# A change to a kernel

A Trainium2 kernel in Tile for eight cores. Each change is traced through the code before it is run; then its result is given, and at the end why.

## The inputs

From the reference program:

~~~python
kernel_name = 'mk_prb_d1_jaxref_r8_1775c2'
~~~

The reference program's inputs, by name, type and shape, before any split over the cores:

~~~text
L0_attn_hidden_states: bfloat16 [8, 256, 128]
L0_attn_Wq: bfloat16 [128, 128]
L0_attn_Wf: bfloat16 [128, 128]
L0_attn_Wi: bfloat16 [128, 128]
L0_attn_g_weight: bfloat16 [128]
L0_attn_Wo: bfloat16 [128, 128]
L0_ffn_centroids: bfloat16 [8, 128]
L0_ffn_Wp: bfloat16 [128, 128]
L0_ffn_bp: bfloat16 [128]
L0_ffn_W1: bfloat16 [8, 128, 512]
L0_ffn_b1: bfloat16 [8, 512]
L0_ffn_W2: bfloat16 [8, 512, 128]
L0_ffn_b2: bfloat16 [8, 128]
~~~

## The kernel

This version passes the check below.

~~~python
import concourse.bass as bass
import concourse.tile as tile
from concourse import mybir
from concourse.libnrt import (
    PhysicalAddress,
    get_dma_mask_from_physical,
    logical_to_physical_core_id,
)
F32 = mybir.dt.float32
F16 = mybir.dt.float16
BF16 = mybir.dt.bfloat16
U32 = mybir.dt.uint32
ALU = mybir.AluOpType
ACT = mybir.ActivationFunctionType
ENG = mybir.EngineType
H = 8
DK = 16
D = 128
T = 256
E = 8
F = 512
PE_BIAS = (0, 1, 2)
NTOK = 12
def input_shard_spec():
    return {"L0_attn_hidden_states": (("core_a", "core_b", "hbm"), None, None)}
def kernel(tc: tile.TileContext, ins: dict, outs: list) -> None:
    nc = tc.nc
    out = outs[0]
    x_d = ins["L0_attn_hidden_states"]
    V, S, P, PE, SP = nc.vector, nc.scalar, nc.gpsimd, nc.tensor, nc.sync
    with (
        tc.sbuf_pool(name="const", bufs=1) as cp,
        tc.sbuf_pool(name="work", bufs=1) as wp,
        tc.psum_pool(name="ph", bufs=2) as php,
        tc.psum_pool(name="py", bufs=2) as pyp,
        tc.psum_pool(name="pd", bufs=3) as pdp,
        tc.psum_pool(name="po", bufs=1) as pop,
        tc.manual_schedule(engines={ENG.PE, ENG.Activation, ENG.DVE, ENG.Pool, ENG.SP}),
    ):
        x = cp.tile([128, 2, D], BF16, name="x")
        wf = cp.tile([D, D], BF16, name="wf")
        wq = cp.tile([D, D], BF16, name="wq")
        wi = cp.tile([D, D], BF16, name="wi")
        wo = cp.tile([D, D], BF16, name="wo")
        wpj = cp.tile([D, D], BF16, name="wpj")
        gw = cp.tile([D, 1], BF16, name="gw")
        bp = cp.tile([D, 1], BF16, name="bp")
        cen = cp.tile([128, D], BF16, name="cen")
        b1r = cp.tile([128, F], BF16, name="b1r")
        otk = cp.tile([128, 2, H, DK], BF16, name="otk")
        b1c = cp.tile([128, E, 4], BF16, name="b1c")
        b2 = cp.tile([128, 2, D], BF16, name="b2")
        w1 = cp.tile([D, E, F], BF16, name="w1")
        w2 = cp.tile([128, E, 4, D], BF16, name="w2")
        land = cp.tile([128, 8, 2 * D], BF16, name="land")
        onesf = cp.tile([128, 128], F32, name="onesf")
        onesb = cp.tile([128, 1], BF16, name="onesb")
        identf = cp.tile([128, 128], F32, name="identf")
        identb = cp.tile([128, 128], BF16, name="identb")
        iden16 = cp.tile([128, 128], F16, name="iden16")
        bo = cp.tile([128, H], BF16, name="bo")
        bow = cp.tile([128, H, DK], BF16, name="bow")
        zb = cp.tile([128, 144], BF16, name="zb")
        pwn = cp.tile([128, 2], F32, name="pwn")
        pwh = cp.tile([128, 4], F32, name="pwh")
        epst = cp.tile([128, 1], F32, name="epst")
        iot = cp.tile([128, E], U32, name="iot")
        xT = cp.tile([D, T + 1], F16, name="xT")
        dx = cp.tile([D, T], F16, name="dx")
        wie = cp.tile([D, DK, H, DK], BF16, name="wie")
        dum = cp.tile([128, 512], BF16, name="dum")
        scr = cp.tile([128, 2], F32, name="scr")
        combp = wp.tile([128, 128], F32, name="combp")
        w1v = ins["L0_ffn_W1"].rearrange("e d f -> d e f")
        w2v = ins["L0_ffn_W2"].rearrange("e (p j) d -> p e j d", j=4)
        SP.dma_start(out=x[:], in_=x_d[0].rearrange("(p i) d -> p i d", i=2))
        V.memset(cen[:].bitcast(U32), 0)
        S.dma_start(out=cen[0:E, :], in_=ins["L0_ffn_centroids"][:, :])
        SP.dma_start(out=wi[:], in_=ins["L0_attn_Wi"][:, :])
        S.dma_start(out=wf[:], in_=ins["L0_attn_Wf"][:, :])
        V.memset(dum[:].bitcast(U32), 0)
        V.memset(epst[:], 1e-5)
        V.memset(xT[:, 0:1], 0.0)
        V.memset(b1r[:].bitcast(U32), 0)
        V.memset(land[:].bitcast(F32), 0.0)
        V.memset(onesb[:], 1.0)
        SP.dma_start(out=wpj[:], in_=ins["L0_ffn_Wp"][:, :])
        SP.dma_start(out=wq[:], in_=ins["L0_attn_Wq"][:, :])
        SP.dma_start(out=bp[:], in_=ins["L0_ffn_bp"][:].rearrange("(p o) -> p o", o=1))
        SP.dma_start(out=w1[:, 0:1], in_=w1v[:, 0:1])
        SP.dma_start(out=b1r[0:E, :], in_=ins["L0_ffn_b1"][:, :])
        SP.dma_start(out=w2[:, 0:1], in_=w2v[:, 0:1])
        SP.dma_start(out=b1c[:], in_=ins["L0_ffn_b1"].rearrange("e (p j) -> p e j", j=4))
        SP.dma_start(out=w1[:, 1:3], in_=w1v[:, 1:3])
        SP.dma_start(out=w2[:, 1:3], in_=w2v[:, 1:3])
        SP.dma_start(out=w1[:, 3:5], in_=w1v[:, 3:5])
        SP.dma_start(out=w2[:, 3:5], in_=w2v[:, 3:5])
        SP.dma_start(out=gw[:], in_=ins["L0_attn_g_weight"][:].rearrange("(p o) -> p o", o=1))
        SP.dma_start(out=w1[:, 5:8], in_=w1v[:, 5:8])
        SP.dma_start(out=wo[:], in_=ins["L0_attn_Wo"][:, :])
        SP.dma_start(out=w2[:, 5:8], in_=w2v[:, 5:8])
        P.memset(onesf[:], 1.0)
        P.affine_select(out=identf[:], in_=onesf[:], pattern=[[-1, 128]], compare_op=ALU.is_equal,
                        fill=0.0, base=0, channel_multiplier=1)
        P.tensor_copy(iden16[:], identf[:])
        P.tensor_copy(identb[:], identf[:])
        P.memset(pwn[:], -0.5)
        P.memset(pwh[:], 0.5)
        P.memset(zb[:], 0.0)
        P.memset(bo[:], 0.125)
        P.affine_select(out=bo[:], in_=bo[:], pattern=[[-DK, H]], compare_op=ALU.is_ge,
                        fill=0.0, base=0, channel_multiplier=1)
        P.affine_select(out=bo[:], in_=bo[:], pattern=[[DK, H]], compare_op=ALU.is_ge,
                        fill=0.0, base=DK - 1, channel_multiplier=-1)
        P.iota(iot[:], pattern=[[1, E]], base=0, channel_multiplier=0)
        P.memset(b2[:].bitcast(U32), 0)
        P.memset(combp[:], 0.0)
        P.memset(otk[:], 0.0)
        for i in range(2):
            SP.dma_start(out=b2[8 * i : 8 * i + 8, i], in_=ins["L0_ffn_b2"][:, :])
        S.activation(scr[:, 0:1], epst[:], ACT.Sqrt)
        warm = php.tile([128, 512], F32, name="warm", tag="h")
        for _ in range(8):
            PE.matmul(warm[:], lhsT=dum[:, 0:128], rhs=dum[:], start=True, stop=True)
        cj = wp.tile([128, D], F16, name="cj")
        cs = wp.tile([128, 1], F32, name="cs")
        cm_ = wp.tile([128, 1], F32, name="cm_")
        ci = wp.tile([128, 1], F32, name="ci")
        csq = wp.tile([128, D], BF16, name="csq")
        wiv = wi[:].rearrange("d (h j) -> d j h", j=DK)
        def widen(c, eng):
            dst = wie[:, 4 * c : 4 * c + 4]
            src = wiv[:, 4 * c : 4 * c + 4].unsqueeze(3).to_broadcast([D, 4, H, DK])
            eng.tensor_copy(dst, src)
        st = wp.tile([128, 2, 6], F32, name="st")
        mv = wp.tile([128, 2, 2], F32, name="mv")
        for i in range(2):
            V.bn_stats(out=st[:, i], in_=x[:, i])
        for i in range(2):
            V.bn_aggr(out=mv[:, i], in_=st[:, i])
        V.scalar_tensor_tensor(csq[:], in0=cen[:], scalar=1.0, in1=cen[:], op0=ALU.mult, op1=ALU.mult,
                               accum_out=cs[:])
        P.tensor_scalar(cm_[:], cs[:], 1e-14, None, op0=ALU.max)
        P.tensor_tensor(ci[:], cm_[:], pwn[:, 0:1], op=ALU.pow)
        P.tensor_scalar(ci[:], ci[:], 0.95, 1.0, op0=ALU.mult, op1=ALU.min)
        widen(0, P)
        P.tensor_scalar(cj[:], cen[:], ci[:], None, op0=ALU.mult)
        widen(1, P)
        P.tensor_copy(zb[:, 15:143:DK], bo[:])
        P.tensor_copy(bow[:], bo[:].unsqueeze(2).to_broadcast([128, H, DK]))
        widen(2, P)
        widen(3, P)
        sd = wp.tile([128, 2], F32, name="sd")
        rstd = wp.tile([128, 2], F32, name="rstd")
        S.activation(sd[:], mv[:, :, 1], ACT.Sqrt, bias=epst[:])
        S.activation(scr[:, 1:2], epst[:], ACT.Gelu)
        V.reciprocal(rstd[:], sd[:])
        xn = wp.tile([128, 2, D], F16, name="xn")
        for i in range(2):
            V.tensor_scalar(xn[:, i], x[:, i], mv[:, i, 0:1], rstd[:, i : i + 1],
                            op0=ALU.subtract, op1=ALU.mult)
        xtp = [pop.tile([D, 128], F16, name="xtp0", tag="o"), pyp.tile([D, 128], F16, name="xtp1", tag="y")]
        for i in range(2):
            PE.transpose(xtp[i][:], xn[:, i], iden16[:])
        rps = pdp.tile([128, 3, 16], F32, name="rps", tag="d")
        PE.matmul(rps[:, 2, 0:8], lhsT=cs[:].to_broadcast([128, 128]), rhs=identf[:, 0:8], start=True, stop=True)
        xTt = xT[:, 1 : T + 1]
        V.tensor_copy(xT[:, 1 : T + 1 : 2], xtp[0][:])
        S.activation(xT[:, 2 : T + 1 : 2], xtp[1][:], ACT.Copy)
        fps = pdp.tile([128, T], F32, name="fps", tag="d")
        PE.matmul(fps[:], lhsT=wf[:], rhs=xTt, start=True, stop=True)
        V.tensor_tensor(dx[:], xT[:, 0:T], xTt, op=ALU.subtract)
        xp = pyp.tile([D, T], F32, name="xp", tag="y")
        PE.matmul(xp[:], lhsT=wpj[:], rhs=xTt, start=True, stop=True)
        qps = pyp.tile([128, T], F32, name="qps", tag="y")
        PE.matmul(qps[:], lhsT=wq[:], rhs=xTt, start=True, stop=True)
        tf = wp.tile([128, T], F32, name="tf")
        a = wp.tile([128, T], F32, name="a")
        tq = wp.tile([128, T], F32, name="tq")
        q = wp.tile([128, T], BF16, name="q")
        bpf = wp.tile([D, 1], F32, name="bpf")
        xps = wp.tile([D, T], F16, name="xps")
        xpq = wp.tile([D, T], BF16, name="xpq")
        dtiles = {}
        def dpair(j2):
            dps = pdp.tile([128, 2, T], F32, name="dps", tag="d")
            for jj in range(2):
                PE.matmul(dps[:, jj], lhsT=wie[:, 2 * j2 + jj].rearrange("d h k -> d (h k)"), rhs=dx[:],
                          start=True, stop=True)
            dtiles[j2] = dps
        us = wp.tile([128, DK, T], BF16, name="us")
        qus = wp.tile([128, DK, T], BF16, name="qus")
        def scan(j):
            V.tensor_tensor_scan(us[:, j], dtiles[j // 2][:, j % 2], a[:], 0.0, op0=ALU.add, op1=ALU.mult)
        def qmul(j, eng, n=1):
            if n == 1:
                eng.tensor_tensor(qus[:, j], us[:, j], q[:], op=ALU.mult)
            else:
                eng.tensor_tensor(qus[:, j : j + n], us[:, j : j + n],
                                  q[:].unsqueeze(1).to_broadcast([128, n, T]), op=ALU.mult)
        hps_of = {}
        hs = wp.tile([128, 2 * E, 2, T], BF16, name="hs")
        def mm1(n):
            e, h2 = divmod(n, 2)
            hps = php.tile([128, 2, T], F32, name="hps", tag="h")
            for k in range(2):
                j = 2 * h2 + k
                if e in PE_BIAS:
                    PE.matmul(hps[:, k], lhsT=b1r[:, j::4], rhs=identb[:, e : e + 1].to_broadcast([128, T]),
                              start=True, stop=False)
                PE.matmul(hps[:, k], lhsT=w1[:, e, j::4], rhs=xTt, start=e not in PE_BIAS, stop=True)
            hps_of[n] = hps
        def gelu(n):
            e, h2 = divmod(n, 2)
            if e in PE_BIAS:
                S.activation(hs[:, n], hps_of[n][:], ACT.Gelu)
            else:
                for k in range(2):
                    S.activation(hs[:, n, k], hps_of[n][:, k], ACT.Gelu,
                                 bias=b1f[:, e, 2 * h2 + k : 2 * h2 + k + 1])
        yps = {}
        def mm2(n):
            e, h2 = divmod(n, 2)
            g = e // 2
            if n % 4 == 0:
                yps[g] = pyp.tile([128, 2, 2, D], F32, name="yps", tag="y")
            for i in range(2):
                for k in range(2):
                    PE.matmul(yps[g][:, e % 2, i], lhsT=hs[:, n, k, i::2], rhs=w2[:, e, 2 * h2 + k],
                              start=(n % 4 == 0 and i == 0 and k == 0),
                              stop=(n % 4 == 3 and i == 1 and k == 1), skip_group_check=True)
        def red(j):
            if j < NTOK:
                for i in range(2):
                    PE.matmul(otok[:, i, :, j], lhsT=qus[:, j, i::2], rhs=bo[:], start=True, stop=True)
            else:
                PE.matmul(ops, lhsT=zb[:, 15 - j : 143 - j], rhs=qus[:, j], start=False, stop=(j == DK - 1),
                          skip_group_check=True)
        yc = wp.tile([128, E // 2, 2, 2, D], BF16, name="yc")
        def combine(g, eng):
            if eng is S:
                for e2 in range(2):
                    for i in range(2):
                        S.activation(yc[:, g, e2, i], yps[g][:, e2, i], ACT.Copy,
                                     scale=comb[:, i, 2 * g + e2 : 2 * g + e2 + 1])
            else:
                eng.tensor_tensor(yc[:, g], yps[g][:],
                                  comb[:, :, 2 * g : 2 * g + 2].rearrange("p i e -> p e i").unsqueeze(3)
                                  .to_broadcast([128, 2, 2, D]), op=ALU.mult)
        def gather(g):
            for e2 in range(2):
                PE.matmul(rest_ps, lhsT=identb[:],
                          rhs=yc[:, g, e2].rearrange("p i d -> p (i d)"), start=False,
                          stop=(g == 3 and e2 == 1), skip_group_check=True)
        rt = wp.tile([128, 2, 9], F32, name="rt")
        ss = wp.tile([128, 2], F32, name="ss")
        sm = wp.tile([128, 2], F32, name="sm")
        xn2 = wp.tile([128, 2], F32, name="xn2")
        omx = wp.tile([128, 2], F32, name="omx")
        cn2 = wp.tile([128, E], F32, name="cn2")
        omc = wp.tile([128, E], F32, name="omc")
        base = wp.tile([128, 2, E], F32, name="base")
        df = wp.tile([128, 2, E], F32, name="df")
        dn = wp.tile([128, 2, E], F32, name="dn")
        na = wp.tile([128, 2, E], F32, name="na")
        mx = wp.tile([128, 2, 8], F32, name="mx")
        mi = wp.tile([128, 2, 8], U32, name="mi")
        ar = wp.tile([128, 2, 2], F32, name="ar")
        zm = wp.tile([128, 2, 2], F32, name="zm")
        z = wp.tile([128, 2, 2], F32, name="z")
        rc = wp.tile([128, 2], F32, name="rc")
        tw = wp.tile([128, 2, 2], F32, name="tw")
        cm = wp.tile([128, 2, 2, E], F32, name="cm")
        comb = combp[:, 0:16].rearrange("p (i e) -> p i e", i=2)
        cT = wp.tile([D, E], F16, name="cT")
        b1f = wp.tile([128, E, 4], F32, name="b1f")
        gwf = wp.tile([D, 1], F32, name="gwf")
        wog = wp.tile([D, D], BF16, name="wog")
        qv = wp.tile([128, T], BF16, name="qv")
        S.activation(bpf[:], bp[:], ACT.Copy)
        S.activation(tf[:], fps[:], ACT.Tanh, scale=0.5)
        S.activation(xps[:], xp[:], ACT.Identity, bias=bpf[:])
        S.activation(xpq[:], xp[:], ACT.Square, bias=bpf[:])
        V.tensor_scalar(cn2[:], rps[:, 2, 0:8], 0.9025, None, op0=ALU.min)
        V.tensor_scalar(omc[:], rps[:, 2, 0:8], 0.9025, 1.0, op0=ALU.min, op1=ALU.subtract)
        V.tensor_scalar(a[:], tf[:], 0.5, 0.5, op0=ALU.mult, op1=ALU.add)
        dpair(0)
        mm1(0)
        ctp = pdp.tile([D, 128], F16, name="ctp", tag="d")
        PE.transpose(ctp[:], cj[:], iden16[:])
        S.activation(cT[:], ctp[:, 0:E], ACT.Copy)
        S.activation(tq[:], qps[:], ACT.Tanh, scale=0.5)
        for i in range(2):
            PE.matmul(rps[:, i, 0:1], lhsT=xpq[:, i::2], rhs=onesb[:], start=True, stop=True)
        for i in range(2):
            PE.matmul(rps[:, i, 1:9], lhsT=xps[:, i::2], rhs=cT[:], start=True, stop=True)
        mm1(1)
        dpair(1)
        scan(0)
        gelu(0)
        V.tensor_scalar(ss[:], rps[:, 0:2, 0], 1e-14, None, op0=ALU.max)
        V.tensor_scalar(xn2[:], rps[:, 0:2, 0], 0.9025, None, op0=ALU.min)
        V.tensor_copy(rt[:, :, 0:8], rps[:, 0:2, 1:9])
        P.tensor_tensor(sm[:], ss[:], pwn[:], op=ALU.pow)
        P.tensor_scalar(sm[:], sm[:], -1.9, -2.0, op0=ALU.mult, op1=ALU.max)
        P.tensor_tensor(df[:], rt[:, :, 0:8], sm[:].unsqueeze(2).to_broadcast([128, 2, E]), op=ALU.mult)
        scan(1)
        gelu(1)
        V.scalar_tensor_tensor(dn[:], in0=xn2[:].unsqueeze(2).to_broadcast([128, 2, E]), scalar=1.0,
                               in1=omc[:].unsqueeze(1).to_broadcast([128, 2, E]), op0=ALU.subtract, op1=ALU.mult)
        V.tensor_tensor(base[:], xn2[:].unsqueeze(2).to_broadcast([128, 2, E]),
                        cn2[:].unsqueeze(1).to_broadcast([128, 2, E]), op=ALU.add)
        V.tensor_scalar(dn[:], dn[:], 1e-7, None, op0=ALU.add)
        V.scalar_tensor_tensor(q[:], in0=tq[:], scalar=1.0, in1=qps[:], op0=ALU.add, op1=ALU.mult)
        V.reciprocal(dn[:], dn[:])
        P.tensor_tensor(df[:], df[:], base[:], op=ALU.add)
        P.tensor_tensor(df[:], df[:], dn[:], op=ALU.mult)
        P.tensor_scalar(na[:], df[:], 5e-8, -2.0, op0=ALU.max, op1=ALU.mult)
        mm1(2)
        scan(2)
        gelu(2)
        dpair(2)
        mm1(3)
        mm2(0)
        vq = pop.tile([128, 2, T], F32, name="vq", tag="o")
        PE.matmul(vq[:, 0], lhsT=wi[:], rhs=xTt, start=True, stop=True)
        PE.matmul(vq[:, 1], lhsT=bow[:].rearrange("p h k -> p (h k)"), rhs=q[:], start=True, stop=True)
        vsb = wp.tile([128, T], F32, name="vsb")
        P.tensor_copy(b1f[:], b1c[:])
        qmul(0, P)
        scan(3)
        for i in range(2):
            V.max(out=mx[:, i], in_=na[:, i])
        V.scalar_tensor_tensor(zm[:], in0=mx[:, :, 0:2], scalar=-2.0, in1=mx[:, :, 0:2], op0=ALU.add, op1=ALU.mult)
        P.tensor_scalar(ar[:], mx[:, :, 0:2], -1.0, 1.0, op0=ALU.mult, op1=ALU.add)
        P.tensor_tensor(z[:], zm[:], pwh[:].rearrange("p (a b) -> p a b", a=2), op=ALU.pow)
        gelu(3)
        S.activation(vsb[:], vq[:, 0], ACT.Copy)
        mm1(4)
        mm2(1)
        scan(4)
        V.tensor_tensor(qv[:], vq[:, 1], vsb[:], op=ALU.mult)
        otok = pop.tile([128, 2, H, DK], F32, name="otok", tag="o")
        P.tensor_tensor(z[:], z[:], ar[:], op=ALU.add)
        gelu(4)
        dpair(3)
        mm1(5)
        mm2(2)
        scan(5)
        V.reciprocal(rc[:], z[:, :, 1])
        V.max_index(out=mi[:, 0], in_max=mx[:, 0], in_values=na[:, 0])
        V.tensor_tensor(rc[:], rc[:], z[:, :, 0], op=ALU.mult)
        V.max_index(out=mi[:, 1], in_max=mx[:, 1], in_values=na[:, 1])
        V.tensor_scalar(tw[:, :, 0], rc[:], 1.0, None, op0=ALU.add)
        V.tensor_tensor(cm[:], iot[:].unsqueeze(1).unsqueeze(1).to_broadcast([128, 2, 2, E]),
                        mi[:, :, 0:2].unsqueeze(3).to_broadcast([128, 2, 2, E]), op=ALU.is_equal)
        V.reciprocal(tw[:, :, 0], tw[:, :, 0])
        P.tensor_copy(gwf[:], gw[:])
        gelu(5)
        mm1(6)
        mm2(3)
        scan(6)
        V.tensor_tensor(tw[:, :, 1], rc[:], tw[:, :, 0], op=ALU.mult)
        gelu(6)
        for j in range(1, 7):
            qmul(j, P)
        dpair(4)
        mm1(7)
        mm2(4)
        red(0)
        scan(7)
        V.tensor_tensor(cm[:], cm[:], tw[:].unsqueeze(3).to_broadcast([128, 2, 2, E]), op=ALU.mult)
        qmul(7, P)
        gelu(7)
        mm1(8)
        mm2(5)
        scan(8)
        V.tensor_tensor(comb, cm[:, :, 0], cm[:, :, 1], op=ALU.add)
        qmul(8, P)
        gelu(8)
        combine(0, S)
        dpair(5)
        mm1(9)
        mm2(6)
        red(1)
        scan(9)
        qmul(9, P)
        gelu(9)
        mm1(10)
        mm2(7)
        red(2)
        scan(10)
        qmul(10, P)
        gelu(10)
        dpair(6)
        mm1(11)
        red(3)
        mm2(8)
        scan(11)
        combine(1, V)
        qmul(11, P)
        gelu(11)
        S.activation(wog[:], wo[:], ACT.Copy, scale=gwf[:])
        mm1(12)
        mm2(9)
        red(4)
        scan(12)
        qmul(12, P)
        gelu(12)
        dpair(7)
        mm1(13)
        mm2(10)
        red(5)
        rest_t = pdp.tile([128, T], F32, name="rest_ps", tag="d")
        rest_ps = rest_t[:]
        PE.matmul(rest_ps, lhsT=identb[:], rhs=x[:].rearrange("p i d -> p (i d)"),
                  start=True, stop=False, skip_group_check=True)
        gather(0)
        scan(13)
        gelu(13)
        mm1(14)
        mm2(11)
        red(6)
        gather(1)
        scan(14)
        gelu(14)
        qmul(13, V, 2)
        mm1(15)
        red(7)
        mm2(12)
        red(8)
        gelu(15)
        mm2(13)
        cbp = php.tile([128, 128], F32, name="cbp", tag="h")
        PE.transpose(cbp[:], combp[:], identf[:])
        cbT = wp.tile([128, 128], BF16, name="cbT")
        S.activation(cbT[:], cbp[:], ACT.Copy)
        mm2(14)
        red(9)
        mm2(15)
        red(10)
        red(11)
        combine(2, S)
        scan(15)
        qmul(15, V)
        S.activation(otk[:, :, :, 0:NTOK], otok[:, :, :, 0:NTOK], ACT.Copy)
        S.activation(scr[:, 0:1], epst[:], ACT.Sqrt)
        ops_t = pdp.tile([128, T], F32, name="ops", tag="d")
        ops = ops_t[:]
        PE.matmul(ops, lhsT=identb[:], rhs=qv[:], start=True, stop=False, skip_group_check=True)
        for j in range(NTOK, DK - 1):
            red(j)
        for i in range(2):
            PE.matmul(ops[:, i::2], lhsT=otk[:, i].rearrange("p h j -> p (h j)"), rhs=identb[:],
                      start=False, stop=False, skip_group_check=True)
        red(15)
        for i in range(2):
            PE.matmul(rest_ps[:, 128 * i : 128 * i + 128], lhsT=cbT[:], rhs=b2[:, i], start=False, stop=False,
                      skip_group_check=True)
        gather(2)
        combine(3, V)
        osb = wp.tile([128, T], BF16, name="osb")
        osq = wp.tile([128, T], BF16, name="osq")
        V.tensor_copy(osb[:], ops)
        S.activation(osq[:], ops, ACT.Square)
        os2 = php.tile([128, 2], F32, name="os2", tag="h")
        for i in range(2):
            PE.matmul(os2[:, i : i + 1], lhsT=osq[:, i::2], rhs=onesb[:], start=True, stop=True)
        rs = wp.tile([128, 2], F32, name="rs")
        S.activation(rs[:], os2[:], ACT.Sqrt, scale=1.0 / D, bias=epst[:])
        aps = pdp.tile([128, 2, D], F32, name="aps", tag="d")
        for i in range(2):
            PE.matmul(aps[:, i], lhsT=osb[:, i::2], rhs=wog[:], start=True, stop=True)
        gather(3)
        V.reciprocal(rs[:], rs[:])
        att = wp.tile([128, 2, D], F32, name="att")
        for i in range(2):
            S.activation(att[:, i], aps[:, i], ACT.Copy, scale=rs[:, i : i + 1])
        mine = wp.tile([128, 2, D], BF16, name="mine")
        for i in range(2):
            V.tensor_tensor(mine[:, i], rest_ps[:, D * i : D * i + D], att[:, i], op=ALU.add)
        outv = out.rearrange("r (p i) d -> p r (i d)", i=2)
        mine_f = mine[:].rearrange("p i d -> p (i d)")
        SP.dma_start(out=outv[:, 0], in_=mine_f)
        with tc.collective(replica_groups=[list(range(8))], shared_outs=[land[:]], sems=1) as cc:
            for arm in tc.SwitchCoreId([mybir.EngineType.Pool]):
                rank = arm.logical % 8
                base = arm.logical - rank
                root = logical_to_physical_core_id(base, arm.node_id_4, trn_type="TRN2")
                phys = int(arm) % 128
                if rank == 0:
                    total = 0
                    for r in range(1, 8):
                        src = logical_to_physical_core_id(base + r, arm.node_id_4, trn_type="TRN2")
                        total += bin(get_dma_mask_from_physical(src, root)).count("1")
                    cc.wait_entry_barrier(synchronizes=[land[:]])
                    cc.wait_inc(cc.sems[0], total, acquire=[land[:]])
                else:
                    pa = PhysicalAddress.from_phys(root, node_id=arm.node_id_4)
                    cc.remote_dma(land[:, rank, :], mine_f, remote_sem=cc.sems[0], pid=pa.pnc,
                                  routing_id=pa.rid, dma_engine_mask=get_dma_mask_from_physical(phys, root))
        SP.dma_start(out=outv[:, 1:8], in_=land[:, 1:8])
~~~

## The check

Each version is built for the chip and then run in the instruction-level simulator with its race detector on. The run must end, and the outputs must be finite and agree with the reference within bounds. A version can fail by a data race, a semaphore race, a deadlock, NaN or inf, wrong values, a read of memory that it has not written, or a refusal by the build. The simulator fills memory that was never written with NaN and refuses most reads of bytes that still belong to an earlier tile. Tile gives a tile its slot at its first write; tiles of one tag take their slots in the order in which the code first writes them, while other ready work may be reordered; a deadlock over slots is found when the kernel is built. The race detector takes semaphore waits and drains, with what follows from them, as order. Queue order serves between TensorE's matmuls and transposes, except in the row-tile case below; on another engine it does not order a compute instruction's write after an earlier compute instruction's read, whatever the distance. It also counts as data races, when nothing orders them, two engines on one PSUM bank and 32-partition quadrant, reads included; two matmuls from different row tiles of one tiling mode into one bank and quadrant; and two Pool instructions in which different Q7 cores both read or both write the same 16 partitions, the cores being counted from each operand's start partition. A wait on an engine's compute instruction covers its earlier compute instructions. Most reads of SBUF or PSUM bytes last written under another tensor's name are refused, padding included.

## Change 1, to the kernel above

~~~diff
--- before.py
+++ after.py
@@ -19,7 +19,7 @@
 T = 256
 E = 8
 F = 512
-PE_BIAS = (0, 1, 2)
+PE_BIAS = (0,)
 NTOK = 12
 def input_shard_spec():
     return {"L0_attn_hidden_states": (("core_a", "core_b", "hbm"), None, None)}
@@ -148,8 +148,6 @@
         widen(1, P)
         P.tensor_copy(zb[:, 15:143:DK], bo[:])
         P.tensor_copy(bow[:], bo[:].unsqueeze(2).to_broadcast([128, H, DK]))
-        widen(2, P)
-        widen(3, P)
         sd = wp.tile([128, 2], F32, name="sd")
         rstd = wp.tile([128, 2], F32, name="rstd")
         S.activation(sd[:], mv[:, :, 1], ACT.Sqrt, bias=epst[:])
@@ -237,16 +235,17 @@
                 PE.matmul(ops, lhsT=zb[:, 15 - j : 143 - j], rhs=qus[:, j], start=False, stop=(j == DK - 1),
                           skip_group_check=True)
         yc = wp.tile([128, E // 2, 2, 2, D], BF16, name="yc")
-        def combine(g, eng):
+        def combine(g, eng, e2s=(0, 1)):
             if eng is S:
-                for e2 in range(2):
+                for e2 in e2s:
                     for i in range(2):
                         S.activation(yc[:, g, e2, i], yps[g][:, e2, i], ACT.Copy,
                                      scale=comb[:, i, 2 * g + e2 : 2 * g + e2 + 1])
             else:
-                eng.tensor_tensor(yc[:, g], yps[g][:],
-                                  comb[:, :, 2 * g : 2 * g + 2].rearrange("p i e -> p e i").unsqueeze(3)
-                                  .to_broadcast([128, 2, 2, D]), op=ALU.mult)
+                lo, n = e2s[0], len(e2s)
+                eng.tensor_tensor(yc[:, g, lo : lo + n], yps[g][:, lo : lo + n],
+                                  comb[:, :, 2 * g + lo : 2 * g + lo + n].rearrange("p i e -> p e i").unsqueeze(3)
+                                  .to_broadcast([128, n, 2, D]), op=ALU.mult)
         def gather(g):
             for e2 in range(2):
                 PE.matmul(rest_ps, lhsT=identb[:],
@@ -317,8 +316,15 @@
         P.tensor_tensor(df[:], df[:], dn[:], op=ALU.mult)
         P.tensor_scalar(na[:], df[:], 5e-8, -2.0, op0=ALU.max, op1=ALU.mult)
         mm1(2)
+        P.tensor_copy(b1f[:], b1c[:])
+        widen(2, P)
         scan(2)
         gelu(2)
+        for i in range(2):
+            V.max(out=mx[:, i], in_=na[:, i])
+        V.scalar_tensor_tensor(zm[:], in0=mx[:, :, 0:2], scalar=-2.0, in1=mx[:, :, 0:2], op0=ALU.add, op1=ALU.mult)
+        P.tensor_scalar(ar[:], mx[:, :, 0:2], -1.0, 1.0, op0=ALU.mult, op1=ALU.add)
+        P.tensor_tensor(z[:], zm[:], pwh[:].rearrange("p (a b) -> p a b", a=2), op=ALU.pow)
         dpair(2)
         mm1(3)
         mm2(0)
@@ -326,14 +332,7 @@
         PE.matmul(vq[:, 0], lhsT=wi[:], rhs=xTt, start=True, stop=True)
         PE.matmul(vq[:, 1], lhsT=bow[:].rearrange("p h k -> p (h k)"), rhs=q[:], start=True, stop=True)
         vsb = wp.tile([128, T], F32, name="vsb")
-        P.tensor_copy(b1f[:], b1c[:])
-        qmul(0, P)
         scan(3)
-        for i in range(2):
-            V.max(out=mx[:, i], in_=na[:, i])
-        V.scalar_tensor_tensor(zm[:], in0=mx[:, :, 0:2], scalar=-2.0, in1=mx[:, :, 0:2], op0=ALU.add, op1=ALU.mult)
-        P.tensor_scalar(ar[:], mx[:, :, 0:2], -1.0, 1.0, op0=ALU.mult, op1=ALU.add)
-        P.tensor_tensor(z[:], zm[:], pwh[:].rearrange("p (a b) -> p a b", a=2), op=ALU.pow)
         gelu(3)
         S.activation(vsb[:], vq[:, 0], ACT.Copy)
         mm1(4)
@@ -343,10 +342,6 @@
         otok = pop.tile([128, 2, H, DK], F32, name="otok", tag="o")
         P.tensor_tensor(z[:], z[:], ar[:], op=ALU.add)
         gelu(4)
-        dpair(3)
-        mm1(5)
-        mm2(2)
-        scan(5)
         V.reciprocal(rc[:], z[:, :, 1])
         V.max_index(out=mi[:, 0], in_max=mx[:, 0], in_values=na[:, 0])
         V.tensor_tensor(rc[:], rc[:], z[:, :, 0], op=ALU.mult)
@@ -355,27 +350,34 @@
         V.tensor_tensor(cm[:], iot[:].unsqueeze(1).unsqueeze(1).to_broadcast([128, 2, 2, E]),
                         mi[:, :, 0:2].unsqueeze(3).to_broadcast([128, 2, 2, E]), op=ALU.is_equal)
         V.reciprocal(tw[:, :, 0], tw[:, :, 0])
+        widen(3, P)
+        for j in range(4):
+            qmul(j, P)
+        dpair(3)
+        mm1(5)
+        mm2(2)
+        scan(5)
+        V.tensor_tensor(tw[:, :, 1], rc[:], tw[:, :, 0], op=ALU.mult)
         P.tensor_copy(gwf[:], gw[:])
         gelu(5)
         mm1(6)
         mm2(3)
         scan(6)
-        V.tensor_tensor(tw[:, :, 1], rc[:], tw[:, :, 0], op=ALU.mult)
+        V.tensor_tensor(cm[:], cm[:], tw[:].unsqueeze(3).to_broadcast([128, 2, 2, E]), op=ALU.mult)
         gelu(6)
-        for j in range(1, 7):
+        for j in range(4, 7):
             qmul(j, P)
         dpair(4)
         mm1(7)
         mm2(4)
         red(0)
         scan(7)
-        V.tensor_tensor(cm[:], cm[:], tw[:].unsqueeze(3).to_broadcast([128, 2, 2, E]), op=ALU.mult)
+        V.tensor_tensor(comb, cm[:, :, 0], cm[:, :, 1], op=ALU.add)
         qmul(7, P)
         gelu(7)
         mm1(8)
         mm2(5)
         scan(8)
-        V.tensor_tensor(comb, cm[:, :, 0], cm[:, :, 1], op=ALU.add)
         qmul(8, P)
         gelu(8)
         combine(0, S)
@@ -426,43 +428,41 @@
         gelu(14)
         qmul(13, V, 2)
         mm1(15)
-        red(7)
+        for j in range(7, NTOK):
+            red(j)
+        S.activation(otk[:, :, :, 0:NTOK], otok[:, :, :, 0:NTOK], ACT.Copy)
         mm2(12)
-        red(8)
         gelu(15)
-        mm2(13)
         cbp = php.tile([128, 128], F32, name="cbp", tag="h")
         PE.transpose(cbp[:], combp[:], identf[:])
         cbT = wp.tile([128, 128], BF16, name="cbT")
         S.activation(cbT[:], cbp[:], ACT.Copy)
-        mm2(14)
-        red(9)
-        mm2(15)
-        red(10)
-        red(11)
-        combine(2, S)
-        scan(15)
-        qmul(15, V)
-        S.activation(otk[:, :, :, 0:NTOK], otok[:, :, :, 0:NTOK], ACT.Copy)
         S.activation(scr[:, 0:1], epst[:], ACT.Sqrt)
         ops_t = pdp.tile([128, T], F32, name="ops", tag="d")
         ops = ops_t[:]
         PE.matmul(ops, lhsT=identb[:], rhs=qv[:], start=True, stop=False, skip_group_check=True)
+        mm2(13)
+        mm2(14)
+        for i in range(2):
+            PE.matmul(ops[:, i::2], lhsT=otk[:, i].rearrange("p h j -> p (h j)"), rhs=identb[:],
+                      start=False, stop=False, skip_group_check=True)
         for j in range(NTOK, DK - 1):
             red(j)
-        for i in range(2):
-            PE.matmul(ops[:, i::2], lhsT=otk[:, i].rearrange("p h j -> p (h j)"), rhs=identb[:],
-                      start=False, stop=False, skip_group_check=True)
+        scan(15)
+        qmul(15, V)
+        mm2(15)
         red(15)
         for i in range(2):
             PE.matmul(rest_ps[:, 128 * i : 128 * i + 128], lhsT=cbT[:], rhs=b2[:, i], start=False, stop=False,
                       skip_group_check=True)
+        combine(2, V)
         gather(2)
-        combine(3, V)
         osb = wp.tile([128, T], BF16, name="osb")
         osq = wp.tile([128, T], BF16, name="osq")
         V.tensor_copy(osb[:], ops)
         S.activation(osq[:], ops, ACT.Square)
+        combine(3, S, e2s=(0,))
+        combine(3, V, e2s=(1,))
         os2 = php.tile([128, 2], F32, name="os2", tag="h")
         for i in range(2):
             PE.matmul(os2[:, i : i + 1], lhsT=osq[:, i::2], rhs=onesb[:], start=True, stop=True)
~~~

### Trace

1. The hunks, in order.
 - `PE_BIAS = (0,)`: expert 1 and 2 hidden tiles (n = 2..5) lose the bias matmul and take their bias from `b1f` inside `gelu`.
 - `widen(2, P)` and `widen(3, P)` leave the setup: Pool writes to `wie[:, 8:12]` and `wie[:, 12:16]`.
 - `combine` gains `e2s`; its slices of `yc`, `yps[g]` and `comb` change.
 - After `mm1(2)`: the `b1f` copy and the block `mx`, `zm`, `ar`, `z` arrive earlier, and `widen(2, P)` enters. The old copies and `qmul(0, P)` go.
 - `dpair(3)`, `mm1(5)`, `mm2(2)`, `scan(5)` move behind the routing block; `widen(3, P)` and `qmul` 0..3 enter; the second `tw` half, the `cm` product and `comb` move.
 - Tail: `red(7..11)` and the `otk` copy come early, `ops` is opened before `mm2(13)`, the `otk` matmuls precede `red(12..14)`, `scan(15)` goes later, `combine(2)` moves to V, `combine(3)` is split over S and V.

2. `PE_BIAS`. In `mm1(2)`, e = 1, so each k issues one matmul with `start=True, stop=True` into `hps[:, k]`, 256 fp32, half of a 2 KiB bank. Does the k = 1 start damage half 0? The Trainium skill (PSUM) states that `first_mm` clears written-bits over the bank and not data; nothing accumulates onto half 0 afterwards, so its values stay. The first reader of `b1f` is now `gelu(2)`, with columns `b1f[:, 1, 0]` and `b1f[:, 1, 1]`. The writer `P.tensor_copy(b1f[:], b1c[:])` stands between `mm1(2)` and `gelu(2)`, under that name. `gelu(0)` and `gelu(1)` have e = 0 and do not touch it. Layout: partition p, column j of `b1f` is f = 4p + j; `w1[:, e, j::4]` puts f = 4m + j on partition m. They agree.

3. Does ScalarE waiting for the `b1f` copy close a circle? Pool before the copy runs `sm`, `df`, `df + base`, `df * dn`, `na`. These need `ss`, `rt`, `base`, `dn`, all on V before `scan(2)`. V up to there needs `tq` (S, before `gelu(0)`), `qps`, `rps`, and `dtiles[0]` for scans 0 and 1. None needs `gelu(2)`. No circle.

4. `widen`. Chunk c covers `wie` 4c..4c+3, and `dpair(j2)` reads 2·j2 and 2·j2+1. dpair(0..3) read 0..7, chunks 0 and 1, still in the setup. dpair(4) reads 8, 9: `widen(2, P)` is written well before it. dpair(6) reads 12, 13: `widen(3, P)` is before `dpair(3)` already. dpair(7) reads 14, 15, the same chunk. Every chunk has its writer before its first read.

5. Routing block. `V.max` on `na` follows the `na` write. V stands after `scan(2)` and waits for Pool's `na`, whose inputs precede `scan(2)` on V. Pool then does `ar`, `z`; its `z` add follows after `scan(4)`; V's `reciprocal(rc)` follows that. `tw[:, :, 0]` is finished before `scan(5)`, `tw[:, :, 1]` after it, the `cm` product after `scan(6)`, `comb` after `scan(7)`. The first consumer, `combine(0, S)`, is after `scan(8)`. All reads come after their writers.

6. `qmul` coverage: 0..3, then `range(4, 7)` gives 4, 5, 6, then 7..12 on P, 13 and 14 on V, 15 on V. Each index occurs once. `qmul(3)` needs `us[3]` from `scan(3)`, earlier. `red(0)` after `mm2(4)` finds `qus[0]` written. Pool instructions here span 128 partitions from 0, so each core keeps its own 16.

7. Tag "d", three slots: `rps, fps, dps0, ctp, dps1..dps7, rest_ps, ops, aps`. Question: does opening `ops` before `scan(15)` run out? At `ops`, `dps7` is live until `scan(15)` and `rest_ps` lives to the end. The third slot is that of `dps6`, whose last reader is `scan(13)`, earlier on V and needing nothing from `ops`. `aps` takes the slot of `dps7` after `scan(15)`; V reaches `scan(15)` after `qmul(13, V, 2)` without waiting for later PE work. The slots suffice.

8. Tag "h", two slots: `cbp` waits for `gelu(14)`, `os2` for `gelu(15)`. On S, the `otk` copy now stands ahead of `gelu(15)` and waits for `red(11)`. On PE, `red(7..11)` follow `mm1(15)` and need Pool's `qmul(11)`, which needs `scan(11)`. `combine(1, V)` sits behind `scan(11)` and needs only `mm2(7)`. Nothing there waits for `gelu(15)`. Tag "y": `yps[3]`, opened at `mm2(12)`, takes the slot of `yps[1]`, freed by `combine(1, V)`; `yps[2]` keeps the other until `combine(2, V)`. Tag "o" is unchanged.

9. `otok`: red 0..6 earlier, `range(7, NTOK)` is 7..11. The copy reads columns 0..11 only, all written. Columns 12..15 of `otk` come from `P.memset(otk[:], 0.0)`.

10. `ops` group: `qv` matmul with `start=True` over all 256 columns, then `otk` halves, red(12), (13), (14), red(15) with `stop=True`. The later `start=True` matmuls in between, such as `cbp`, go to other banks. Sums are the same terms in another order. `qus[15]` is written by `qmul(15, V)` before `red(15)`.

11. `mm2(15)` is now behind `qmul(15, V)` in the code but does not need it; `red(15)` does, and V can supply it. `combine(2, V)` reads `yps[2]`, complete since `mm2(11)`, one PSUM input against SBUF `comb`. `gather(2)` follows it. Legal and ordered.

12. Split `combine(3)`. S does `yc[:, 3, 0, i]` with scale `comb[:, i, 6]`. V has lo = 1, n = 1: `yc[:, 3, 1:2]`, `yps[3][:, 1:2]`, shape [128, 1, 2, 128], with `comb[:, :, 7:8]` permuted to [128, 1, 2] and broadcast. For `combine(1, V)`, lo = 0 and n = 2 reproduce the old slices. Suspicion: `yps[3]` is 2·2·128·4 = 2048 bytes, one bank, now read by S and V with no data dependence. The Trainium skill (PSUM) counts ACT and DVE reads of one bank and quadrant as a collision. The tile framework serializes any same-bank pair of two engines within a tensor, so V's read waits for S's. `V.tensor_copy(osb[:], ops)` beside `S.activation(osq[:], ops, ACT.Square)` is the same pattern in the passing version. Closed by that tracking.

13. Could that serialization loop? S: osq, two S copies, then `rs`, which needs `os2`. V: `combine(2)`, `osb`, `combine(3, V)` after S's copies. PE: `gather(2)`, `os2` (needs osq), `aps` (needs `osb`), `gather(3)` (needs both halves). S's copies need `mm2(15)`, already past. No circle.

14. Weighing. No value is read before its writer, slots balance on all four PSUM tags, and arithmetic is preserved. The collective part is untouched. The riskiest new access is V's read in `combine(3, V, e2s=(1,))` beside S's read of the same bank, closed by same-bank serialization. The forecast is a pass.

Verdict before the run: it passes the check (chance of passing: 90 in 100).

### Result

The version passed the check.

## Why change 1 passed

A near version read memory that it had not written, or went out of bounds:

~~~text
concourse.bass_interp.WorkerFailure: Worker process crashed during simulation: 1 (exit code 1), 2 (exit code 1), 3 (exit code 1), 4 (exit code 1), 5 (exit code 1), 6 (exit code 1), 7 (exit code 1), 8 (exit code 1)
Worker 1 raised RuntimeError: Attempt to read data for sbuf tensor b1f_276 (id: 80) accessed memory that's uninitialized
(The other workers' errors are in this exception's `raised`, and on stderr.)
~~~

From that version to this one (the hunks that bear on the fault; 7 others are left out):

~~~diff
--- before.py
+++ after.py
@@ -319,6 +317,13 @@
         P.tensor_scalar(na[:], df[:], 5e-8, -2.0, op0=ALU.max, op1=ALU.mult)
         mm1(2)
+        P.tensor_copy(b1f[:], b1c[:])
+        widen(2, P)
         scan(2)
         gelu(2)
+        for i in range(2):
+            V.max(out=mx[:, i], in_=na[:, i])
+        V.scalar_tensor_tensor(zm[:], in0=mx[:, :, 0:2], scalar=-2.0, in1=mx[:, :, 0:2], op0=ALU.add, op1=ALU.mult)
+        P.tensor_scalar(ar[:], mx[:, :, 0:2], -1.0, 1.0, op0=ALU.mult, op1=ALU.add)
+        P.tensor_tensor(z[:], zm[:], pwh[:].rearrange("p (a b) -> p a b", a=2), op=ALU.pow)
         dpair(2)
         mm1(3)
@@ -328,12 +333,5 @@
         PE.matmul(vq[:, 1], lhsT=bow[:].rearrange("p h k -> p (h k)"), rhs=q[:], start=True, stop=True)
         vsb = wp.tile([128, T], F32, name="vsb")
-        P.tensor_copy(b1f[:], b1c[:])
-        qmul(0, P)
         scan(3)
-        for i in range(2):
-            V.max(out=mx[:, i], in_=na[:, i])
-        V.scalar_tensor_tensor(zm[:], in0=mx[:, :, 0:2], scalar=-2.0, in1=mx[:, :, 0:2], op0=ALU.add, op1=ALU.mult)
-        P.tensor_scalar(ar[:], mx[:, :, 0:2], -1.0, 1.0, op0=ALU.mult, op1=ALU.add)
-        P.tensor_tensor(z[:], zm[:], pwh[:].rearrange("p (a b) -> p a b", a=2), op=ALU.pow)
         gelu(3)
         S.activation(vsb[:], vq[:, 0], ACT.Copy)
~~~

`PE_BIAS = (0,)` sends expert 1's tiles through the `else` branch of `gelu`, so `gelu(2)` (n = 2, e = 1) reads `b1f[:, 1, 0:1]` and `b1f[:, 1, 1:2]`. With `(0, 1, 2)` the first reader was `gelu(6)`, well behind the copy.

The near version already had the short tuple (no printed hunk changes it, and with `(0, 1, 2)` no read of `b1f` would stand ahead of the copy), but still kept `P.tensor_copy(b1f[:], b1c[:])` after `vsb` is declared, past `gelu(2)`. A read written ahead of its only writer gets no dependency on it; Tile tracks dependencies through the access history of the tile. The bytes of that first read are therefore unwritten on every core, which fits the message on `b1f_276`. The message does not name the instruction, but with the tuple `(0,)` `gelu(2)` is the only read of `b1f` written ahead of that copy.

This version puts the copy between `mm1(2)` and `gelu(2)`. That makes the read wait for Pool. Pool reaches the copy after `na`, whose inputs come from V ahead of `scan(2)` and need nothing from `gelu(2)`, so the wait closes no circle. The deciding rule is the check's: most reads of memory never written are refused, this bias read among them. The moved `widen` calls also precede `dpair(4)` and `dpair(6)`, their first readers.

On a chip. No chip run of this version is shown, and a pass in the simulator leaves that open.

The trace in hindsight. The forecast was right. Step 2 decided it: it took `gelu(2)` as the new first reader of `b1f` and found its writer just ahead; step 3 closed the new wait.

Step 10 is false in "The later `start=True` matmuls in between, such as `cbp`": `PE.transpose(cbp[:], ...)` is written before the `ops` group opens, and between that opening and `red(15)` stand only `mm2(13)`, `mm2(14)`, `mm2(15)`, the two `otk` matmuls and `red(12)` to `red(14)`, with zero `start=True`. Its conclusion stands.

In step 9 the memset writes `otk`, so it is columns 12..15 of `otk` that hold zeros, while those columns of `otok` are never written and never read.

The pass settles the slot doubts of steps 7 and 8, which are decided when the kernel is built, and, for the simulator, the shared-bank read of step 12.

To carry over. When a change widens the set of iterations that take a branch, find the first iteration that now reads the branch's operand and check that the operand's writer is written before it, and that this writer does not itself depend on that reader.
